# A change to a kernel

A Trainium2 kernel in raw Bass. Each change is traced through the code before it is run; then its result is given, and at the end why.

## The inputs

The reference program's inputs, by name, type and shape:

~~~text
L0_attn_a_x: float32 [8, 512, 128]
L0_attn_a_Wq: float32 [128, 128]
L0_attn_a_bq: float32 [128]
L0_attn_a_Wk: float32 [128, 128]
L0_attn_a_bk: float32 [128]
L0_attn_a_Wv: float32 [128, 128]
L0_attn_a_bv: float32 [128]
L0_attn_a_Wo: float32 [128, 128]
L0_attn_a_bo: float32 [128]
L0_attn_a_decay_param: float32 []
L0_attn_b_Wq: float32 [128, 128]
L0_attn_b_bq: float32 [128]
L0_attn_b_Wk: float32 [128, 128]
L0_attn_b_bk: float32 [128]
L0_attn_b_Wv: float32 [128, 128]
L0_attn_b_bv: float32 [128]
L0_attn_b_Wo: float32 [128, 128]
L0_attn_b_bo: float32 [128]
L0_attn_b_head_mask: float32 [16]
L0_ffn_centroids: float32 [8, 128]
L0_ffn_ln_g: float32 [8, 128]
L0_ffn_ln_b: float32 [8, 128]
L0_ffn_w1: float32 [8, 512, 128]
L0_ffn_b1: float32 [8, 512]
L0_ffn_w2: float32 [8, 128, 512]
L0_ffn_b2: float32 [8, 128]
~~~

## The kernel

This version passes the check below. Parts that the changes do not touch are left out, as marked.

~~~python
import concourse.bass as bass
from concourse import mybir
from contextlib import ExitStack
F32 = mybir.dt.float32
F32R = mybir.dt.float32r
I32 = mybir.dt.int32
ALU = mybir.AluOpType
ACT = mybir.ActivationFunctionType
AX = mybir.AxisListType
D = 128
B, S = 8, 512
C = S // 128
NT = B * C
E, F = 8, 512
FC = F // 128
TILES = NT + E - 1
H, HD = 16, 8
G = 4
SETS = H // G
# ... lines 20 to 24 left out
def wait(eng, sem, per, b):
    if isinstance(b, int) and b < 0:
        return
    eng.wait_ge(sem, per * (b + 1))
def at_least(eng, sem, value):
    if isinstance(value, int) and value <= 0:
        return
    eng.wait_ge(sem, value)
def apart(eng, sem, value, passed):
    if isinstance(value, int) and value <= 0:
        return
    eng.wait_ge(sem, value)
    eng.sem_inc(passed, 1)
class Round:
    def __init__(self, b, half, par):
        self.b, self.half, self.par = b, half, par
# ... lines 41 to 60 left out
def hybrid(nc, x_in, Wq_a, bq_a, Wk_a, bk_a, Wv_a, bv_a, Wo_a, bo_a, decay,
# ... lines 62 to 64 left out
    with ctx:
        def sb(name, shape, dt=F32, c=ctx):
            return c.enter_context(nc.sbuf_tensor(name, shape, dt))
        early = ExitStack()
        held = []
        def sem(name):
            if held is None:
                return ctx.enter_context(nc.semaphore(name))
            held.append(early.enter_context(nc.semaphore(name)))
            return held[-1]
        PS = ctx.enter_context(nc.psum_tensor("PS", [128, 8, 512], F32))
        bank = [PS[:, i, :] for i in range(8)]
        quad = [b_.rearrange("p (c d) -> p c d", c=C) for b_ in bank]
        sorted_x = nc.dram_tensor("sorted_x", [TILES * 128, D], F32, kind="Internal").ap()
        sorted_y = nc.dram_tensor("sorted_y", [TILES * 128, D], F32, kind="Internal").ap()
        dve_passed, pool_passed, sp_passed = (ctx.enter_context(nc.semaphore(n))
                                              for n in ("dve_passed", "pool_passed", "sp_passed"))
        X = sb("X", [128, NT, D])
        XH = sb("XH", [128, NT, D])
        AFF = sb("AFF", [128, NT, E])
# ... lines 85 to 92 stand in the diff
        ID = CON[:, 0:128]
        LOW = CON[:, 128:256]
# ... lines 95 to 102 left out
        ONES = sb("ONES", [128, 128])
# ... lines 104 to 107 left out
        WB = sb("WB", [128, 4, D])
        REP = sb("REP", [128, 4, D])
# ... lines 110 to 115 stand in the diff
            W1U = sb("W1U", [128, 2, F], c=c0)
            B1E = sb("B1E", [128, E, FC], c=c0)
            B1R = sb("B1R", [128, 2, FC, D], c=c0)
            B2R = sb("B2R", [128, E, D], c=c0)
            SM = sb("SMALL", [61, D], c=c0)
            HM = sb("HM", [1, H], c=c0)
            u_mask, u_maskv = sem("u_mask"), sem("u_maskv")
            WBN = sb("WBN", [128, 4, D], c=c0)
            DT = sb("DT", [128, 4], c=c0)
            u_con, u_small, u_w, u_rep, u_b2 = (sem("u_" + n) for n in ("con", "small", "w", "rep", "b2"))
            u_w1n = [sem(f"u_w1n{i}") for i in range(2)]
            u_w2n = [sem(f"u_w2n{i}") for i in range(2)]
            u_col, u_colv, u_wbt, u_wbv = sem("u_col"), sem("u_colv"), sem("u_wbt"), sem("u_wbv")
            u_w1t, u_w1u, u_w1g, u_w2t, u_w2v = (sem("u_" + n) for n in ("w1t", "w1u", "w1g", "w2t", "w2v"))
            u_b1, u_b1e, u_b1r, u_c2, u_c2v = (sem("u_" + n) for n in ("b1", "b1e", "b1r", "c2", "c2v"))
            u_dec, u_e, u_ones, u_zero, u_xz = (sem("u_" + n) for n in ("dec", "e", "ones", "zero", "xz"))
            ZERO = sb("ZERO", [128, D], c=c0)
            block = c0.enter_context(nc.Block())
            @block.sync
            def _(sp):
                sp.dma_start(CON[:, :], consts).then_inc(u_con, 16)
# ... lines 137 to 145 stand in the diff
                    wait(sp, u_w1t, 1, r.b - 2)
# ... lines 147 to 154 left out
                sp.dma_start(sorted_x.rearrange("(t p) d -> p t d", p=128),
                             ZERO[:, :][:, None, :].broadcast_to([128, TILES, D])).then_inc(u_xz, 16)
                sp.wait_ge(u_xz, 16)
            @block.scalar
            def _(act):
                for k, w in enumerate((Wq_a, Wk_a, Wv_a, Wo_a)):
                    act.dma_start(WA[:, k, :], w).then_inc(u_w, 16)
                for k, v in enumerate((bv_a, bo_a, bv_b, bo_b)):
                    act.dma_start(REP[:, k, :], v[None, :].broadcast_to([128, D])).then_inc(u_rep, 16)
                act.dma_start(B2R[:, :, :], b2[None, :, :].broadcast_to([128, E, D])).then_inc(u_b2, 16)
                act.dma_start(DT[:, 0:1], decay[None, :].broadcast_to([128, 1])).then_inc(u_rep, 16)
# ... lines 166 to 172 stand in the diff
                    act.wait_ge(u_w1t, r.b + 1)
                    wait(act, u_b1, 1, r.b - 2)
                    wait(act, u_w1g, 1, r.b - 2)
                    nc.scalar.copy(W1U[:, r.par, :], bank[r.par][:, :]).then_inc(u_w1u, 1)
                    act.wait_ge(u_w2t, r.b + 1)
                    nc.scalar.copy(W2T[:, ds(r.b, 1), :, :].rearrange("p e c d -> p (e c) d"),
                                   quad[2 + r.par]).then_inc(u_w2v, 1)
                rounds(act, 0, 2, 8, 7, take)
            @block.gpsimd
            def _(pool):
                nc.gpsimd.memset(ONES[:, :], 1.0).then_inc(u_ones, 1)
                pool.wait_ge(u_mask, 16)
                nc.gpsimd.tensor_copy(SM[0:1, :].rearrange("o (h d) -> o h d", h=H),
                                      HM[:, :, None].broadcast_to([1, H, HD])).then_inc(u_maskv, 1)
                nc.gpsimd.memset(ZERO[:, :], 0.0).then_inc(u_zero, 1)
            @block.vector
            def _(dve):
                dve.wait_ge(u_col, 1)
                nc.vector.tensor_copy(COL[:, :], bank[0][:, 0:61]).then_inc(u_colv, 1)
# ... lines 192 to 201 left out
                def fold(r):
# ... lines 203 to 213 left out
                    nc.vector.tensor_copy(B1R[:, r.par, :, :],
                                          b1e[:, :, None].broadcast_to([128, FC, D])).then_inc(u_b1r, 1)
# ... lines 216 to 224 left out
            def _(pe):
                pe.wait_ge(u_con, 16)
                pe.wait_ge(u_small, 128)
                pe.wait_ge(u_maskv, 1)
                nc.tensor.transpose(bank[0][:, 0:61], SM[:, :], ID[0:61, 0:61]).then_inc(u_col, 1)
# ... lines 230 to 234 left out
                pe.wait_ge(u_wbv, 2)
# ... lines 236 to 263 left out
        with ExitStack() as c1:
# ... lines 265 to 283 left out
            x_here = [sem(f"a_x_here{i}") for i in range(2)]
            (stats, aggr, veps, rstd, u_done, xbo, uT, uTv, q_mm, qv, qd, k_mm, ke, kr, kt, v_mm, vv,
             s_mm, sm, kT_mm, kp, U_mm, mem, r_mm, rtv, o_mm, x1, stats1, aggr1, chain1, rstd1, u1, base,
             u1T_mm, u1Tv, aff_mm, affv) = (sem("a_" + n) for n in (
                 "stats aggr veps rstd u xbo uT uTv q qv qd k ke kr kt v vv s sm kT kp U mem r rtv o x1 "
                 "stats1 aggr1 chain1 rstd1 u1 base u1T u1Tv aff affv").split())
            block = c1.enter_context(nc.Block())
            LO, HI, END = 3, 7, 9
            @block.sync
            def _(sp):
                def load(r):
                    wait(sp, x_here[r.par], 16, r.half - 1)
                    sp.dma_start(X[:, ds(C * r.b, C), :],
                                 x_in[ds(r.b, 1), :, :].rearrange("o (c p) d -> p (o c) d", p=128)
                                 ).then_inc(x_here[r.par], 16)
                rounds(sp, 0, 2, 8, 7, load)
            @block.vector
            def _(dve):
# ... lines 302 to 345 left out
                def step(t):
# ... lines 347 to 367 left out
                    if t.within(B):
# ... lines 369 to 374 left out
                        dve.wait_ge(v_mm, r.b + 1)
                        nc.vector.tensor_tensor(V[r.par][:, :, :], quad[3],
                                                BVA[:, None, :].broadcast_to([128, C, D]), ALU.add).then_inc(vv, 1)
# ... lines 378 to 390 left out
            def _(pool):
# ... lines 392 to 438 left out
            def _(act):
                def step(t):
                    if t.within(B):
                        r = t
                        act.wait_ge(uT, r.b + 1)
                        wait(act, v_mm, 1, r.b - 2)
                        nc.scalar.copy(UT[r.par][:, :], bank[0][:, :]).then_inc(uTv, 1)
                    if (t + -1).within(B):
# ... lines 447 to 449 left out
                        nc.scalar.mul(KP[r.par][:, :, :], quad[3], DEC[:, 128:129]).then_inc(kp, 1)
                    if t.within(B):
# ... lines 452 to 455 left out
                        nc.scalar.activation(QT[r.par][:, :], bank[1][:, :], ACT.Identity, bias=BQA).then_inc(qv, 1)
                        act.wait_ge(k_mm, r.b + 1)
                        wait(act, kt, 1, r.b - 2)
                        nc.scalar.activation(KE[r.par][:, :], bank[2][:, :], ACT.Exp, bias=BKA).then_inc(ke, 1)
                        nc.scalar.activation(KR[r.par][:, :], bank[2][:, :], ACT.Relu, bias=BKA).then_inc(kr, 1)
                    if (t + -1).within(B):
# ... lines 462 to 464 left out
                        nc.scalar.copy(RT[r.par][:, :], bank[5][:, :]).then_inc(rtv, 1)
                    if (t + -2).within(B):
# ... lines 467 to 469 left out
                        nc.scalar.copy(U1T[r.par][:, :], bank[0][:, :]).then_inc(u1Tv, 1)
                rounds(act, 0, LO, HI, END, step)
            @block.tensor
            def _(pe):
                def step(t):
# ... lines 475 to 519 left out
                    if f.within(B):
# ... lines 521 to 524 left out
                        i.then_inc(v_mm, 1)
# ... lines 526 to 553 left out
        if upto == 1:
            with ExitStack() as cd:
                dd = sem("dd")
                block = cd.enter_context(nc.Block())
                @block.sync
                def _(sp):
                    for k, t in enumerate((X[:, :, :], XH[:, :, :])):
                        sp.dma_start(dbg[k].rearrange("(t p) d -> p t d", p=128), t).then_inc(dd, 16)
                    sp.dma_start(dbg[2, :, 0:8].rearrange("(t p) d -> p t d", p=128), AFF[:, :, :]).then_inc(dd, 16)
                    sp.dma_start(dbg[2, 0:128, 8:72], W1T[:, 3, 0:64]).then_inc(dd, 16)
                    sp.dma_start(dbg[2, 128:256, 8:72], C2[:, 3, 0:64]).then_inc(dd, 16)
# ... lines 565 to 572 stand in the diff
                EQ = sb(f"EQ{tag}", [128, NT, E], c=c)
                KEY = sb(f"KEY{tag}", [128, NT, E], c=c)
# ... lines 575 to 588 left out
                amax, exd, onehot, counts, chain, pos = (sem(f"r{tag}_{n}") for n in
                                                         ("amax", "exd", "onehot", "counts", "chain", "pos"))
                idx_here, xs_here = sem(f"r{tag}_idx"), sem(f"r{tag}_xs")
                sent = [sem(f"r{tag}_sent{i}") for i in range(2)]
                block = c.enter_context(nc.Block())
                code = CODE[:, None, :].broadcast_to([128, NT, E])
                @block.vector
                def _(dve):
# ... lines 597 to 631 left out
                    link(nc.vector.tensor_tensor(CMP[:, :, :], ROW39[0:1, :, None].broadcast_to([1, TILES, E - 1]),
                                                 CUM[0:1, None, 0:E - 1].broadcast_to([1, TILES, E - 1]),
# ... lines 634 to 636 left out
                    dve.wait_ge(pos, 1)
                    def stage(r):
# ... lines 639 to 644 stand in the diff
                    nc.scalar.activation(EX[:, :], AM[:, :], ACT.Exp, scale=-1.0).then_inc(exd, 1)
                    def stage(r):
                        at_least(act, sent[r.par], 16 * C * r.half)
                        nc.scalar.copy(XS[r.par][:, :, :], XH[:, ds(C * r.b, C), :]).then_inc(xs_here, 1)
                    rounds(act, 0, 2, 8, 7, stage)
                @block.tensor
                def _(pe):
                    pe.wait_ge(onehot, 1)
                    oh = OH[:, :, :].rearrange("p e t -> p (e t)")
                    nc.tensor.matmul(bank[0][:, 0:E * NT], LOW, oh, start=True, stop=True)
                    nc.tensor.matmul(bank[1][:, 0:E * NT], ONES[:, :], oh, start=True, stop=True).then_inc(counts, 1)
                @block.gpsimd
                def _(pool):
                    def send(r):
                        pool.wait_ge(idx_here, r.b + 1)
                        apart(pool, xs_here, r.b + 1, pool_passed)
                        for c_ in range(C):
                            nc.gpsimd.indirect_dma_start(
                                sorted_x, bass.IndirectOffsetOnAxis(ap=IDX[r.par][:, c_:c_ + 1], axis=0),
                                XS[r.par][:, c_, :], None).then_inc(sent[r.par], 16)
                    rounds(pool, 0, 2, 8, 7, send)
# ... lines 666 to 672 stand in the diff
                XT = [sb(f"f{tag}_xt{i}", [128, 128], c=c) for i in range(NB)]
                HM = [sb(f"f{tag}_h{i}", [128, FC, 128], c=c) for i in range(NB)]
                Y = [sb(f"f{tag}_y{i}", [128, D], c=c) for i in range(NB)]
                x_in_ = [sem(f"f{tag}_xin{i}") for i in range(NB)]
                w_in = [sem(f"f{tag}_win{i}") for i in range(NB)]
                y_out = [sem(f"f{tag}_yout{i}") for i in range(NB)]
                xt_mm, xtv, h_mm, hv, y_mm, yv = (sem(f"f{tag}_" + n) for n in ("xt", "xtv", "h", "hv", "y", "yv"))
                XB, HB, YB = (0, 1, 0), (3, 4, 5), (2, 6, 7)
                block = c.enter_context(nc.Block())
# ... lines 682 to 696 left out
                def _(sp):
                    def load(t, use, k):
                        at_least(sp, xt_mm, t - 2)
                        sp.dma_start(XT_IN[k][:, :], sorted_x[ds(128 * t, 128), :]).then_inc(x_in_[k], 16)
                        e = expert(sp, t)
                        at_least(sp, h_mm, t - 2)
                        sp.dma_start(W1B[k][:, :], W1T[:, ds(e, 1), :].rearrange("p e f -> p (e f)")
                                     ).then_inc(w_in[k], 16)
                    tiles(sp, load, 0)
                @block.gpsimd
                def _(pool):
                    def store(t, use, k):
                        pool.wait_ge(yv, t + 1)
                        nc.gpsimd.dma_start(sorted_y[ds(128 * t, 128), :], Y[k][:, :]).then_inc(y_out[k], 16)
                    tiles(pool, store, 0)
                    for k in range(NB):
                        pool.wait_ge(y_out[k], 16 * TILES // NB)
                @block.scalar
                def _(act):
                    def step(t, use, k):
                        act.wait_ge(xt_mm, t + 1)
                        at_least(act, h_mm, t - 2)
                        nc.scalar.copy(XT[k][:, :], bank[XB[k]][:, 0:128]).then_inc(xtv, 1)
                    tiles(act, step, 0)
                @block.vector
                def _(dve):
                    def step(t, use, k):
                        z = back(t, use, k, 0)
                        if z:
                            e = expert(dve, z[0])
                            dve.wait_ge(h_mm, z[0] + 1)
                            at_least(dve, y_mm, z[0] - 2)
                            nc.vector.tensor_tensor(
                                HM[k][:, :, :], quad[HB[k]],
                                NB1[:, ds(e, 1), :].rearrange("p e c -> p (e c)")[:, :, None]
                                .broadcast_to([128, FC, 128]), ALU.max).then_inc(hv, 1)
                        z = back(t, use, k, 1)
                        if z:
                            e = expert(dve, z[0])
                            dve.wait_ge(y_mm, z[0] + 1)
                            at_least(dve, y_out[z[2]], 16 * z[1])
                            nc.vector.tensor_tensor(Y[z[2]][:, :], bank[YB[z[2]]][:, 0:D],
                                                    C2[:, ds(e, 1), :].rearrange("p e d -> p (e d)"),
                                                    ALU.add).then_inc(yv, 1)
                    tiles(dve, step, 1)
                @block.tensor
                def _(pe):
                    def step(t, use, k):
                        z = back(t, use, k, 0)
                        if z:
                            pe.wait_ge(x_in_[k], 16 * (use + 1))
                            at_least(pe, xtv, t - (0, 2, 1)[k])
                            nc.tensor.transpose(bank[XB[k]][:, 0:128], XT_IN[k][:, :], ID).then_inc(xt_mm, 1)
# ... lines 750 to 760 left out
                        if z:
# ... lines 762 to 765 left out
                            for f in range(FC):
                                m = nc.tensor.matmul(bank[YB[kk]][:, 0:D], HM[kk][:, f, :],
                                                     W2T[:, ds(e, 1), f, :].rearrange("p e d -> p (e d)"),
                                                     start=(f == 0), stop=(f == FC - 1))
                            m.then_inc(y_mm, 1)
                    tiles(pe, step, 2)
        def attention():
            with ExitStack() as c:
# ... lines 774 to 798 stand in the diff
                 u3T_mm, u3Tv, aff_mm, affv) = (sem("b_" + n) for n in (
                     "idx x2 xbo stats aggr veps rstd u2 u2T u2Tv q qf k kf q_parts k_parts "
                     "q_stack k_stack v vv mx_mm mx mh mhl ones_in s exps av o_v "
# ... lines 802 to 807 stand in the diff
                gath = [sem(f"b_gath{i}") for i in range(2)]
                O, MISC = bank[6], bank[7]
                MQ = quad[7]
                SLOTS = SETS * C
# ... lines 812 to 816 left out
                def misc_free(pe, t, k):
                    for back_ in range(1, 3 * SLOTS):
# ... lines 819 to 825 left out
                        at_least(pe, signal, per * r.b + s + 1)
                        return
                def m_slot(t, k):
                    return (t, 2 + k // C) if k < SLOTS // 2 else (t + 1, k // C - 2)
                FIRST, LO, HI, END = -2, 2, 6, 8
# ... lines 831 to 853 stand in the diff
                            r = t + ahead
                            if not r.within(B):
                                continue
                            if what == "q":
                                stack(r, QS, (QHI, QHI, QLO), q_parts, q_stack)
                            if what == "k":
                                stack(r, KS, (KHI, KLO, KHI), k_parts, k_stack)
# ... lines 861 to 876 stand in the diff
                                GA[r.par][:, c_, :], None, sorted_y,
                                bass.IndirectOffsetOnAxis(ap=IDX[r.par][:, c_:c_ + 1], axis=0)
                            ).then_inc(gath[r.par], 16)
                    def maxima(r, s):
                        pool.wait_ge(mx, SLOTS * G * r.b + C * G * (s + 1))
# ... lines 882 to 889 stand in the diff
                        wait(pool, u2, 1, r.b - 2)
# ... lines 891 to 894 left out
                    def rstd_out(r):
# ... lines 896 to 906 left out
                        op(tt[:, 6, :], tt[:, 5, :], EPS1, ALU.add)
# ... lines 908 to 914 stand in the diff
                        nc.gpsimd.tensor_tensor(lo[:, :], full[:, :], hi[:, :].bitcast(F32),
                                                ALU.subtract).then_inc(done, 1)
                    def step(t):
                        for k in range(SLOTS):
                            if k == 0 and (t + 2).within(B):
                                gather(t + 2)
                            if k == 2 and (t + -1).within(B):
                                r = t + -1
                                pool.wait_ge(otr_v, SETS * (r.b + 1))
                                wait(pool, att_mm, 1, r.b - 1)
                                nc.gpsimd.tensor_tensor(ATB[r.par][:, :, :], AT[r.par][:, :, :],
                                                        BVB[:, None, :].broadcast_to([128, C, D]),
                                                        ALU.add).then_inc(atb, 1)
# ... lines 928 to 941 left out
                            if k == 13 and (t + -1).within(B):
# ... lines 943 to 945 left out
                                nc.gpsimd.tensor_tensor(xb, xb, U3[r.par][:, :, :], ALU.add).then_inc(base, 1)
# ... lines 947 to 951 left out
                @block.vector
                def _(dve):
# ... lines 954 to 959 stand in the diff
                        dve.wait_ge(gath[r.par], 16 * C * (r.half + 1))
                        for c_ in range(C):
                            i = nc.vector.scalar_tensor_tensor(xs(r, c_), GA[r.par][:, c_, :],
                                                               ALPHA[:, ds(C * r.b + c_, 1)], xs(r, c_),
                                                               ALU.mult, ALU.add)
                        i.then_inc(x2, 1)
# ... lines 966 to 977 left out
                    def step(t):
                        for k in range(SLOTS):
# ... lines 980 to 982 left out
                            if r.within(B):
                                for g in range(G):
                                    n = SLOTS * G * r.b + C * G * s + G * (k % C) + g
                                    dve.wait_ge(mx_mm, n + 1)
# ... lines 987 to 990 left out
                            if what == "otr" and r.within(B):
                                n = SETS * r.b + s
                                rows = MQ.rearrange("p c (g a) -> p c g a", g=G)
                                dve.wait_ge(otr_mm, n + 1)
# ... lines 995 to 1001 stand in the diff
                                    ALU.mult).then_inc(otr_v, 1)
# ... lines 1003 to 1028 left out
                            if what == "aff" and r.within(B):
                                apart(dve, aff_mm, r.b + 1, dve_passed)
# ... lines 1031 to 1033 left out
                            if k == 4 and (t + 2).within(B):
                                add_ffn(t + 2)
# ... lines 1036 to 1042 stand in the diff
                                                                ALU.subtract, ALU.mult)
                                i.then_inc(u2, 1)
                    rounds(dve, FIRST, LO, HI, END, step)
                @block.scalar
                def _(act):
# ... lines 1048 to 1053 left out
                    def step(t):
                        for k in range(SLOTS):
                            if t.within(B):
                                r = t
                                for j in range(2):
                                    act.wait_ge(s_mm, 2 * SLOTS * r.b + 2 * k + j + 1)
                                    at_least(act, av, SLOTS * r.b + k - 1)
                                    nc.scalar.activation(P[k % 2][:, 2 * j:2 * j + 2, :], PS[:, 2 * j:2 * j + 2, :],
                                                         ACT.Exp, scale=SCALE).then_inc(exps, 1)
                            what, ahead, s = misc[k]
                            r = t + ahead
# ... lines 1065 to 1077 stand in the diff
                                    wait(act, q_parts, 1, r.b - 1)
                                    nc.scalar.activation(QF[:, :], MISC, ACT.Identity, bias=BQB).then_inc(qf, 1)
# ... lines 1080 to 1083 left out
                                if what == "v":
                                    act.wait_ge(v_mm, r.b + 1)
# ... lines 1086 to 1088 left out
                                if what == "att":
                                    act.wait_ge(att_mm, r.b + 1)
                                    wait(act, o_mm, 1, r.b - 1)
                                    nc.scalar.copy(ATT[r.par][:, :], MISC).then_inc(att_v, 1)
                                if what == "u3T":
                                    act.wait_ge(u3T_mm, r.b + 1)
                                    wait(act, aff_mm, 1, r.b - 1)
                                    nc.scalar.copy(U3T[r.par][:, :], MISC).then_inc(u3Tv, 1)
                            if k % C == 0:
                                r, s = (t, k // C - 1) if k else (t + -1, SETS - 1)
                                if r.within(B):
                                    n = SETS * r.b + s
                                    act.wait_ge(av, SLOTS * r.b + C * (s + 1))
                                    at_least(act, otr_mm, n - 1)
                                    nc.scalar.copy(OSB[s % 2][:, :], O).then_inc(o_v, 1)
                    rounds(act, FIRST, LO, HI, END, step)
                @block.tensor
                def _(pe):
                    pe.wait_ge(ones_in, 16 * 2 * G)
                    pe.wait_ge(vones, 1)
                    def products(r, k):
                        s, c_ = k // C, k % C
                        if c_ == 0:
                            at_least(pe, o_v, SETS * r.b + s)
                            if k == 0:
                                pe.wait_ge(vv, r.b + 1)
                        pe.wait_ge(exps, 2 * (SLOTS * r.b + k + 1))
# ... lines 1116 to 1119 left out
                    def step(t):
                        for k in range(SLOTS):
                            for j in range(2):
# ... lines 1123 to 1147 stand in the diff
                            if r.within(B):
                                misc_free(pe, t, k)
                                if what == "u2T":
# ... lines 1151 to 1153 left out
                                    i.then_inc(u2T_mm, 1)
# ... lines 1155 to 1160 left out
                                if what == "mt":
# ... lines 1162 to 1168 stand in the diff
                                    pe.wait_ge(u2Tv, r.b + 1)
                                    nc.tensor.matmul(MISC, WB[:, 0 if what == "q" else 1, :], U2T[r.par][:, :],
                                                     start=True, stop=True).then_inc(q_mm if what == "q" else k_mm, 1)
                                if what == "v":
# ... lines 1173 to 1175 left out
                                    i.then_inc(v_mm, 1)
                                if what == "att":
                                    pe.wait_ge(atb, r.b + 1)
# ... lines 1179 to 1203 left out
        def finish():
            with ExitStack() as c:
                IDX = [sb(f"z_IDX{i}", [128, C], I32, c=c) for i in range(2)]
                GA = [sb(f"z_GA{i}", [128, C, D], c=c) for i in range(2)]
                idx_here, done = sem("z_idx"), sem("z_done")
                gath = [sem(f"z_gath{i}") for i in range(2)]
                stored = sem("z_stored")
                block = c.enter_context(nc.Block())
                @block.gpsimd
                def _(pool):
                    def gather(r):
                        wait(pool, done, 1, r.b - 2)
                        apart(pool, idx_here, r.b + 1, pool_passed)
                        for c_ in range(C):
                            nc.gpsimd.indirect_dma_start(
                                GA[r.par][:, c_, :], None, sorted_y,
                                bass.IndirectOffsetOnAxis(ap=IDX[r.par][:, c_:c_ + 1], axis=0)
                            ).then_inc(gath[r.par], 16)
                    rounds(pool, 0, 2, 8, 7, gather)
                @block.vector
                def _(dve):
                    def index(r):
                        apart(dve, gath[r.par], 16 * C * r.half, dve_passed)
                        nc.vector.tensor_copy(IDX[r.par][:, :], POS[:, ds(C * r.b, C)]).then_inc(idx_here, 1)
                    def add(r):
                        if (r + 1).within(B):
                            index(r + 1)
                        dve.wait_ge(gath[r.par], 16 * C * (r.half + 1))
                        for c_ in range(C):
                            xs = X[:, ds(C * r.b + c_, 1), :].rearrange("p o d -> p (o d)")
                            i = nc.vector.scalar_tensor_tensor(xs, GA[r.par][:, c_, :],
                                                               ALPHA[:, ds(C * r.b + c_, 1)], xs,
                                                               ALU.mult, ALU.add)
                        i.then_inc(done, 1)
                    index(Round(0, 0, 0))
                    rounds(dve, 0, 1, 7, 7, add)
                @block.sync
                def _(sp):
                    def store(r):
                        sp.wait_ge(done, r.b + 1)
                        sp.dma_start(out[ds(r.b, 1), :, :].rearrange("o (c p) d -> p (o c) d", p=128),
                                     X[:, ds(C * r.b, C), :]).then_inc(stored, 16)
                    rounds(sp, 0, 2, 8, 7, store)
                    sp.wait_ge(stored, 16 * B)
        def dump(n, parts):
            with ExitStack() as cd:
                dd = sem("dd")
                cd.enter_context(nc.allow_non_contiguous_dma(reason="debug"))
                block = cd.enter_context(nc.Block())
                @block.sync
                def _(sp):
                    for o, i in parts:
                        sp.dma_start(o, i).then_inc(dd, 16)
                    sp.wait_ge(dd, 16 * len(parts))
        with nc.Block() as block:
            @block.gpsimd
            def _(pool):
                for s in held:
# ... lines 1262 to 1273 stand in the diff
        attention()
        if upto == 4:
# ... lines 1276 to 1283 stand in the diff
        'L0_attn_b_Wk', 'L0_attn_b_bk', 'L0_attn_b_Wv', 'L0_attn_b_bv', 'L0_attn_b_Wo', 'L0_attn_b_bo',
# ... lines 1285 to 1319 left out
~~~

## The check

Each version is built for the chip and then run in the instruction-level simulator with its race detector on. The run must end, and the outputs must be finite and agree with the reference within bounds. A version can fail by a data race, a semaphore race, a deadlock, NaN or inf, wrong values, a read of memory that it has not written, or a refusal by the build. The simulator fills memory that was never written with NaN and refuses most reads of bytes that still belong to an earlier tile. The race detector takes semaphore waits and drains, with what follows from them, as order. Queue order serves between TensorE's matmuls and transposes, except in the row-tile case below; on another engine it does not order a compute instruction's write after an earlier compute instruction's read, whatever the distance. It also counts as data races, when nothing orders them, two engines on one PSUM bank and 32-partition quadrant, reads included; two matmuls from different row tiles of one tiling mode into one bank and quadrant; and two Pool instructions in which different Q7 cores both read or both write the same 16 partitions, the cores being counted from each operand's start partition. A wait on an engine's compute instruction covers its earlier compute instructions. Most reads of SBUF or PSUM bytes last written under another tensor's name are refused, padding included.

## Change 1, to the kernel above

~~~diff
--- before.py
+++ after.py
@@ -85,8 +85,6 @@
         POS = sb("POS", [128, NT], I32)
         ALPHA = sb("ALPHA", [128, NT])
         TE = sb("TE", [1, TILES], I32)
-        W1T = sb("W1T", [128, E, F])
-        W2T = sb("W2T", [128, E, FC, D])
         NB1 = sb("NB1", [128, E, FC])
         C2 = sb("C2", [128, E, D])
         CON = sb("CON", [128, 1080])
@@ -110,6 +108,11 @@
         DEC = sb("DEC", [128, 129])
         DROW = sb("DROW", [128, 129])
         BVA, BOA, BVB, BOB = (REP[:, k, :] for k in range(4))
+        weights = ExitStack()
+        W1T = sb("W1T", [128, E, F], c=weights)
+        W2T = sb("W2T", [128, E, FC, D], c=weights)
+        w1_dram = nc.dram_tensor("w1_kept", [128, E * F], F32, kind="Internal").ap()
+        w2_dram = nc.dram_tensor("w2_kept", [128, E * F], F32, kind="Internal").ap()
         with ExitStack() as c0:
             W1N = sb("W1N", [128, 2, FC, D], c=c0)
             W2N = sb("W2N", [128, 2, F], c=c0)
@@ -137,9 +140,12 @@
                 sp.dma_start(HM[:, :], head_mask[None, :]).then_inc(u_mask, 16)
                 rows = [(ln_g, 1, 9), (ln_b, 9, 17), (b1.rearrange("e (c f) -> (e c) f", c=FC), 17, 49),
                         (cent, 49, 57), (bq_a[None, :], 57, 58), (bk_a[None, :], 58, 59),
-                        (bq_b[None, :], 59, 60), (bk_b[None, :], 60, 61)]
+                        ]
                 for src, a, z in rows:
                     sp.dma_start(SM[a:z, :], src).then_inc(u_small, 16)
+                for src, a in ((bq_b, 59), (bk_b, 60)):
+                    sp.dma_start(SM[a:a + 1, :].rearrange("o (g d s) -> o g d s", g=G, s=SETS),
+                                 src[None, :].rearrange("o (s g d) -> o g d s", g=G, s=SETS)).then_inc(u_small, 16)
                 for k, w in enumerate((Wq_b, Wk_b, Wv_b, Wo_b)):
                     sp.dma_start(WBN[:, k, :], w).then_inc(u_w, 16)
                 def load(r):
@@ -166,7 +172,10 @@
                 act.wait_ge(u_rep, 80)
                 nc.scalar.activation(DT[:, 1:2], DT[:, 0:1], ACT.Exp, scale=-1.0).then_inc(u_e, 1)
                 act.wait_ge(u_wbt, 1)
-                nc.scalar.copy(WB[:, 0:3, :], quad[1][:, 0:3, :]).then_inc(u_wbv, 1)
+                for k in range(2):
+                    nc.scalar.copy(WB[:, k, :].rearrange("p (g d s) -> p g s d", g=G, s=SETS),
+                                   quad[1][:, k, :].rearrange("p (s g d) -> p g s d", g=G, s=SETS))
+                nc.scalar.copy(WB[:, 2, :], quad[1][:, 2, :]).then_inc(u_wbv, 1)
                 act.wait_ge(u_colv, 1)
                 nc.scalar.mul(WB[:, 3, :], quad[1][:, 3, :], MASKH).then_inc(u_wbv, 1)
                 def take(r):
@@ -565,8 +574,9 @@
                     sp.dma_start(dbg[2, 256:384, 8:40], NB1[:, :, :].rearrange("p e c -> p (e c)")).then_inc(dd, 16)
                     sp.wait_ge(dd, 96)
             return
-        def route(tag):
+        def route(tag, W1T, W2T):
             with ExitStack() as c:
+                w_kept = sem(f"r{tag}_w")
                 AM = sb(f"AM{tag}", [128, NT], c=c)
                 EX = sb(f"EX{tag}", [128, NT], c=c)
                 EX1 = sb(f"EX1{tag}", [128, NT], c=c)
@@ -639,6 +649,12 @@
                         apart(dve, sent[r.par], 16 * C * r.half, dve_passed)
                         nc.vector.tensor_copy(IDX[r.par][:, :], POS[:, ds(C * r.b, C)]).then_inc(idx_here, 1)
                     rounds(dve, 0, 2, 8, 7, stage)
+                @block.sync
+                def _(sp):
+                    for kept, w in ((w1_dram, W1T[:, :, :].rearrange("p e f -> p (e f)")),
+                                    (w2_dram, W2T[:, :, :, :].rearrange("p e c d -> p (e c d)"))):
+                        sp.dma_start(*((kept, w) if tag == 1 else (w, kept))).then_inc(w_kept, 16)
+                    sp.wait_ge(w_kept, 32)
                 @block.scalar
                 def _(act):
                     act.wait_ge(amax, 1)
@@ -666,7 +682,7 @@
                     for i in range(2):
                         pool.wait_ge(sent[i], 16 * C * B // 2)
         NB = 3
-        def experts(tag):
+        def experts(tag, W1T, W2T):
             with ExitStack() as c:
                 XT_IN = [sb(f"f{tag}_x{i}", [128, D], c=c) for i in range(NB)]
                 W1B = [sb(f"f{tag}_w{i}", [128, F], c=c) for i in range(NB)]
@@ -774,25 +790,27 @@
                 def two(name, shape, dt=F32):
                     return [sb(f"b_{name}{i}", shape, dt, c=c) for i in range(2)]
                 IDX = two("IDX", [128, C], I32)
-                GA = two("GA", [128, C, D])
+                GA = [sb("b_GA", [128, C, D], c=c)] * 2
                 st, mv, st3, mv3 = two("st", [128, C, 6]), two("mv", [128, C, 2]), two("st3", [128, C, 6]), \
                     two("mv3", [128, C, 2])
                 tmp = two("tmp", [128, 8, C])
-                U2, U2T = two("U2", [128, C, D]), two("U2T", [128, S])
+                U2, U2T = [sb("b_U2", [128, C, D], c=c)] * 2, [sb("b_U2T", [128, S], c=c)] * 2
                 QF, KF = sb("b_QF", [128, S], c=c), sb("b_KF", [128, S], c=c)
                 QHI, QLO = sb("b_QHI", [128, S], F32R, c=c), sb("b_QLO", [128, S], F32R, c=c)
                 KHI, KLO = sb("b_KHI", [128, S], F32R, c=c), sb("b_KLO", [128, S], F32R, c=c)
-                QS, KS = two("QS", [128, SETS, S], F32R), two("KS", [128, SETS, S], F32R)
+                QS, KS = two("QS", [128, SETS, S], F32R), two("KS", [128, SETS, G, S], F32R)
+                ZERO = sb("b_ZERO", [G, S], c=c)
                 VA = two("VA", [128, C, H, AUG])
                 NM = two("NM", [128, SETS, C, G])
                 MH = two("MH", [128, SETS, C, G], F32R)
-                MHL = two("MHL", [128, SETS, C, G, 2])
+                MHL = two("MHL", [128, SETS, C, 2, G])
                 MTS = [sb(f"b_MTS{i}", [2 * G, S], F32R, c=c) for i in range(2)]
                 P = two("P", [128, G, S])
                 OSB = two("OSB", [128, S])
                 RC = two("RC", [128, C, G])
-                AT, ATB, ATT = two("AT", [128, C, D]), two("ATB", [128, C, D]), two("ATT", [128, S])
-                U3, U3T = two("U3", [128, C, D]), two("U3T", [128, S])
+                AT, ATB = [sb("b_AT", [128, C, D], c=c)] * 2, [sb("b_ATB", [128, C, D], c=c)] * 2
+                ATT, U3 = [sb("b_ATT", [128, S], c=c)] * 2, [sb("b_U3", [128, C, D], c=c)] * 2
+                U3T = [sb("b_U3T", [128, S], c=c)] * 2
                 (idx_here, x2, xbo, stats, aggr, veps, rstd, u2, u2T_mm, u2Tv, q_mm, qf, k_mm, kf, q_parts, k_parts,
                  q_stack, k_stack, v_mm, vv, mx_mm, mx, mh, mhl, ones_in, s_mm, exps, av, o_v,
                  otr_mm, rc, otr_v, atb, att_mm, att_v, o_mm, x3, stats3, aggr3, chain3, rstd3, u3, base,
@@ -802,6 +820,7 @@
                      "otr rc otr_v atb att att_v o x3 stats3 aggr3 chain3 rstd3 u3 base "
                      "u3T u3Tv aff affv").split())
                 mt_mm = sem("b_mt_mm")
+                k_zero, q_clear = sem("b_k_zero"), sem("b_q_clear")
                 q_hi, k_hi, vones, va_zero = sem("b_q_hi"), sem("b_k_hi"), sem("b_vones"), sem("b_va_zero")
                 mt_v = sem("b_mt_v")
                 mrow = [sem(f"b_mrow{s}") for s in range(SETS)]
@@ -831,23 +850,28 @@
                 block = c.enter_context(nc.Block())
                 @block.sync
                 def _(sp):
+                    sp.wait_ge(k_zero, 1)
                     for p in range(2):
                         for g in range(G):
-                            sp.dma_start(KS[p][32 * g + 24:32 * g + 26, :, :].bitcast(F32)
-                                         .rearrange("r s (c k) -> r (s c) k", c=C),
-                                         ONES[0:2, None, :].broadcast_to([2, SETS * C, 128])
-                                         ).then_inc(ones_in, 16)
+                            for s in range(SETS):
+                                sp.dma_start(KS[p][32 * g + 24:32 * g + 26, s, g, :].bitcast(F32)
+                                             .rearrange("r (c k) -> r c k", c=C),
+                                             ONES[0:2, None, :].broadcast_to([2, C, 128])).then_inc(ones_in, 16)
                     def stack(r, dst, parts, src_ready, done):
                         apart(sp, src_ready, r.b + 1, sp_passed)
-                        apart(sp, done, 16 * 3 * G * SETS * r.b, sp_passed)
+                        apart(sp, done, 16 * 3 * G * r.b, sp_passed)
                         apart(sp, s_mm, 2 * SLOTS * (r.b - 1), sp_passed)
                         for n, part in enumerate(parts):
                             for g in range(G):
+                                z = slice(32 * g + 8 * n, 32 * g + 8 * n + 8)
+                                to = dst[r.par][z, :, :] if dst is QS else dst[r.par][z, :, g, :]
+                                sp.dma_start(to.bitcast(F32), part[32 * g:32 * g + 32, :].bitcast(F32)
+                                             ).then_inc(done, 16)
+                        if dst is QS:
+                            for m in range(2):
                                 for s in range(SETS):
-                                    a = 32 * s + 8 * g
-                                    z = 32 * g + 8 * n
-                                    sp.dma_start(dst[r.par][z:z + 8, s, :].bitcast(F32),
-                                                 part[a:a + 8, :].bitcast(F32)).then_inc(done, 16)
+                                    sp.dma_start(QS[r.par][24 + m:128:32, s, :].bitcast(F32), ZERO[:, :]
+                                                 ).then_inc(q_clear, 16)
                     def step(t):
                         for k in range(SLOTS):
                             what, ahead, s = misc[k]
@@ -861,16 +885,17 @@
                             if what == "mt":
                                 n = SETS * r.b + s
                                 apart(sp, mt_v, n + 1, sp_passed)
-                                apart(sp, mrow[s], 16 * G * r.b, sp_passed)
-                                for g in range(G):
-                                    sp.dma_start(QS[r.par][32 * g + 24:32 * g + 26, s, :].bitcast(F32),
-                                                 MTS[s % 2][2 * g:2 * g + 2, :].bitcast(F32)
+                                apart(sp, mrow[s], 32 * r.b, sp_passed)
+                                at_least(sp, mx_mm, SLOTS * G * r.b + C * G * (s + 1))
+                                for m in range(2):
+                                    sp.dma_start(QS[r.par][24 + m:128:32, s, :].bitcast(F32),
+                                                 MTS[s % 2][G * m:G * m + G, :].bitcast(F32)
                                                  ).then_inc(mrow[s], 16)
                     rounds(sp, FIRST, LO, HI, END, step)
                 @block.gpsimd
                 def _(pool):
                     def gather(r):
-                        wait(pool, x2, 1, r.b - 2)
+                        wait(pool, x2, 1, r.b - 1)
                         apart(pool, idx_here, r.b + 1, pool_passed)
                         for c_ in range(C):
                             nc.gpsimd.indirect_dma_start(
@@ -882,8 +907,8 @@
                         apart(pool, mt_mm, SETS * (r.b - 2) + s + 1, pool_passed)
                         nc.gpsimd.tensor_copy(MH[r.par][:, s, :, :], NM[r.par][:, s, :, :]).then_inc(mh, 1)
                         apart(pool, mh, SETS * r.b + s + 1, pool_passed)
-                        nc.gpsimd.tensor_copy(MHL[r.par][:, s, :, :, 0], MH[r.par][:, s, :, :].bitcast(F32))
-                        nc.gpsimd.tensor_tensor(MHL[r.par][:, s, :, :, 1], NM[r.par][:, s, :, :],
+                        nc.gpsimd.tensor_copy(MHL[r.par][:, s, :, 0, :], MH[r.par][:, s, :, :].bitcast(F32))
+                        nc.gpsimd.tensor_tensor(MHL[r.par][:, s, :, 1, :], NM[r.par][:, s, :, :],
                                                 MH[r.par][:, s, :, :].bitcast(F32), ALU.subtract).then_inc(mhl, 1)
                     def rstd_in(r):
                         pool.wait_ge(aggr, r.b + 1)
@@ -908,7 +933,7 @@
                         op(tt[:, 3, :], tt[:, 6, :], MHALF, ALU.pow)
                         nc.gpsimd.tensor_tensor(tt[:, 7, :], tt[:, 3, :], tt[:, 2, :], ALU.mult).then_inc(rstd3, 1)
                     def parts(r, full, hi, lo, ready, stacked, first, done):
-                        wait(pool, stacked, 16 * 3 * G * SETS, r.b - 1)
+                        wait(pool, stacked, 16 * 3 * G, r.b - 1)
                         apart(pool, ready, r.b + 1, pool_passed)
                         nc.gpsimd.tensor_copy(hi[:, :], full[:, :]).then_inc(first, 1)
                         pool.wait_ge(first, r.b + 1)
@@ -954,6 +979,10 @@
                     for p in range(2):
                         i = nc.vector.memset(VA[p][:, :, :, :], 0.0)
                     i.then_inc(va_zero, 1)
+                    for p in range(2):
+                        nc.vector.memset(KS[p][:, :, :, :].bitcast(F32), 0.0)
+                        nc.vector.memset(QS[p][:, :, :].bitcast(F32), 0.0)
+                    nc.vector.memset(ZERO[:, :], 0.0).then_inc(k_zero, 1)
                     def xs(r, c_):
                         return X[:, ds(C * r.b + c_, 1), :].rearrange("p o d -> p (o d)")
                     def add_ffn(r):
@@ -995,7 +1024,7 @@
                                 nc.vector.reciprocal(RC[s % 2][:, :, :], rows[:, :, :, HD]).then_inc(rc, 1)
                                 dve.wait_ge(rc, n + 1)
                                 if s == 0:
-                                    wait(dve, atb, 1, r.b - 2)
+                                    wait(dve, atb, 1, r.b - 1)
                                 nc.vector.tensor_tensor(
                                     AT[r.par][:, :, 32 * s:32 * s + 32].rearrange("p c (g d) -> p c g d", g=G),
                                     rows[:, :, :, 0:HD], RC[s % 2][:, :, :, None].broadcast_to([128, C, G, HD]),
@@ -1036,7 +1065,7 @@
                             if k == 8 and (t + 2).within(B):
                                 r = t + 2
                                 dve.wait_ge(rstd, r.b + 1)
-                                wait(dve, u2T_mm, 1, r.b - 2)
+                                wait(dve, u2T_mm, 1, r.b - 1)
                                 for c_ in range(C):
                                     i = nc.vector.tensor_scalar(U2[r.par][:, c_, :], xs(r, c_),
                                                                 mv[r.par][:, c_, 0:1], tmp[r.par][:, 0, c_:c_ + 1],
@@ -1065,13 +1094,13 @@
                             if r.within(B):
                                 if what == "u2T":
                                     act.wait_ge(u2T_mm, r.b + 1)
-                                    wait(act, v_mm, 1, r.b - 2)
+                                    wait(act, v_mm, 1, r.b - 1)
                                     nc.scalar.copy(U2T[r.par][:, :], MISC).then_inc(u2Tv, 1)
                                 if what == "mt":
                                     n = SETS * r.b + s
                                     act.wait_ge(mt_mm, n + 1)
                                     sb_, rb = (s - 2, r.b) if s >= 2 else (s + 2, r.b - 1)
-                                    at_least(act, mrow[sb_], 16 * G * (rb + 1))
+                                    at_least(act, mrow[sb_], 32 * (rb + 1))
                                     nc.scalar.copy(MTS[s % 2][:, :], MISC[0:2 * G, :]).then_inc(mt_v, 1)
                                 if what == "q":
                                     act.wait_ge(q_mm, r.b + 1)
@@ -1123,25 +1152,24 @@
                                 if t.within(B):
                                     r, s, c_ = t, k // C, k % C
                                     if c_ == 0 and j == 0:
-                                        pe.wait_ge(mrow[s], 16 * G * (r.b + 1))
+                                        pe.wait_ge(mrow[s], 32 * (r.b + 1))
                                     at_least(pe, exps, 2 * (SLOTS * r.b + k) + j - 1)
                                     for g in (2 * j, 2 * j + 1):
-                                        i = nc.tensor.matmul(bank[g], KS[r.par][32 * g:32 * g + 26, s,
-                                                                                128 * c_:128 * c_ + 128],
-                                                             QS[r.par][32 * g:32 * g + 26, s, :],
-                                                             start=True, stop=True)
+                                        i = nc.tensor.matmul(bank[g], KS[r.par][:, s, g, 128 * c_:128 * c_ + 128],
+                                                             QS[r.par][:, s, :], start=True, stop=True)
                                     i.then_inc(s_mm, 1)
                                 r, s = m_slot(t, k)
                                 if r.within(B):
                                     if k == SLOTS // 2 and j == 0:
-                                        pe.wait_ge(q_stack, 16 * 3 * G * SETS * (r.b + 1))
-                                        pe.wait_ge(k_stack, 16 * 3 * G * SETS * (r.b + 1))
+                                        pe.wait_ge(q_stack, 16 * 3 * G * (r.b + 1))
+                                        pe.wait_ge(k_stack, 16 * 3 * G * (r.b + 1))
+                                        pe.wait_ge(q_clear, 16 * 2 * SETS * (r.b + 1))
                                     for g in (2 * j, 2 * j + 1):
                                         n = SLOTS * G * r.b + C * G * s + G * (k % C) + g
                                         at_least(pe, mx, n - 1)
                                         qt = 128 * (k % C)
-                                        nc.tensor.matmul(bank[4 + g % 2], QS[r.par][32 * g:32 * g + 24, s, qt:qt + 128],
-                                                         KS[r.par][32 * g:32 * g + 24, s, :],
+                                        nc.tensor.matmul(bank[4 + g % 2], QS[r.par][:, s, qt:qt + 128],
+                                                         KS[r.par][:, s, g, :],
                                                          start=True, stop=True).then_inc(mx_mm, 1)
                             what, ahead, s = misc[k]
                             r = t + ahead
@@ -1162,7 +1190,7 @@
                                     pe.wait_ge(mhl, SETS * r.b + s + 1)
                                     for c_ in range(C):
                                         i = nc.tensor.transpose(MQ[0:2 * G, c_, :],
-                                                                MHL[r.par][:, s, c_, :, :].rearrange("p g r -> p (g r)"),
+                                                                MHL[r.par][:, s, c_, :, :].rearrange("p m g -> p (m g)"),
                                                                 ID)
                                     i.then_inc(mt_mm, 1)
                                 if what in ("q", "k"):
@@ -1262,12 +1290,13 @@
                     pool.sem_clear(s)
         held = None
         early.close()
-        route(1)
+        route(1, W1T, W2T)
         if upto == 2:
             return dump(2, [(dbg[0], sorted_x[0:4096, :]), (dbg[1, :, 0:1].rearrange("(t p) o -> p (t o)", p=128), ALPHA[:, :]),
                             (dbg[1, 0:1, 64:103], TE[:, :].bitcast(F32)),
                             (dbg[2, :, 0:1].rearrange("(t p) o -> p (t o)", p=128), POS[:, :].bitcast(F32))])
-        experts(1)
+        experts(1, W1T, W2T)
+        weights.close()
         if upto == 3:
             return dump(3, [(dbg[0], sorted_y[0:4096, :]), (dbg[1, 0:896], sorted_y[4096:, :]),
                             (dbg[2, :, 0:1].rearrange("(t p) o -> p (t o)", p=128), POS[:, :].bitcast(F32))])
@@ -1276,8 +1305,10 @@
             return dump(4, [(dbg[k].rearrange("(t p) d -> p t d", p=128), t) for k, t in
                             enumerate((X[:, :, :], XH[:, :, :]))] +
                         [(dbg[2, :, 0:8].rearrange("(t p) d -> p t d", p=128), AFF[:, :, :])])
-        route(2)
-        experts(2)
+        W1T = sb("W1T2", [128, E, F])
+        W2T = sb("W2T2", [128, E, FC, D])
+        route(2, W1T, W2T)
+        experts(2, W1T, W2T)
         finish()
 _INS = ['L0_attn_a_x', 'L0_attn_a_Wq', 'L0_attn_a_bq', 'L0_attn_a_Wk', 'L0_attn_a_bk', 'L0_attn_a_Wv',
         'L0_attn_a_bv', 'L0_attn_a_Wo', 'L0_attn_a_bo', 'L0_attn_a_decay_param', 'L0_attn_b_Wq', 'L0_attn_b_bq',
~~~

### Trace

**Step 1. Inventory, in diff order.**
- W1T and W2T leave the lasting set and go into `weights`. DRAM `w1_kept` and `w2_kept` are new.
- Setup: `bq_b` and `bk_b` are loaded in (g d s) order, and WB columns 0 and 1 are permuted the same way (bank 1 to WB).
- `route` takes the weights, with a new sync body and a new semaphore `w_kept`.
- `experts` takes the weights.
- Attention: GA, U2, U2T, AT, ATB, ATT, U3, U3T become single. KS gains a G dimension, ZERO is new, and MHL is reordered.
- Semaphores `k_zero` and `q_clear` are new.
- Sync: ones go per (p, g, s). Stacking uses 12 DMAs per call. Rows 24 and 25 of QS are cleared, and `mrow` counts 32 per round.
- Pool, vector and ScalarE waits move from `r.b - 2` to `r.b - 1`. There are memsets of KS, QS and ZERO.
- Scores and maxima are now matmuls over all 128 rows.
- The tail closes `weights` and allocates W1T2 and W2T2.

**Step 2. Setup biases.** Is `u_small` still 128? `rows` now has 6 entries, and the loop over `((bq_b, 59), (bk_b, 60))` adds 2. That is 8 × 16 = 128, which `pe.wait_ge(u_small, 128)` expects. Element (s, g, d) of the source goes to position 32g + 4d + s. The source's last step is 32 elements, so it is slow but addressable.

**Step 3. WB.** Each copy has free dimensions g, s, d of 4, 4, 8. The source steps are 8, 32, 1 and the target steps 32, 1, 4. ScalarE reads PSUM and writes SBUF, both legal. The two `u_wbv` increments remain, on the third copy and on the mul, and a wait on the third covers the first two. Output partition 32g + 4d + s therefore holds feature 32s + 8g + d, matching the bias row that `BQB` should read. The definition of `BQB` is left out.

**Step 4. Keeping the weights.** In `route(1)` two DMAs read W1T and W2T, and `sp.wait_ge(w_kept, 32)` covers both. In `route(2)` the pair is swapped, so W1T2 and W2T2 are written and the same wait precedes the end of the block. The semaphore carries the tag, so each starts at 0. `experts(2)` reads under the names just written. `experts(1)` finishes before `weights.close()`.

**Step 5. Space in attention.** KS grows from 16 KiB to 64 KiB and ZERO adds 2 KiB. The weights give back 32 KiB and eight single buffers give back 16 KiB, so the net is +2 KiB. Printed tensors, with AUG taken as 32, sum to about 156,600 bytes for attention plus about 50,700 lasting. That is 207,300 against about 212,800. Some declarations are left out, so the total is incomplete, but nothing printed exceeds the limit.

**Step 6. Stacking.** For n = 1, g = 2, `z` is partitions 72 to 79 and the source is partitions 64 to 95. Source partition 64 + 4d + s maps to (d, s), and the target is [8, 4, 512] with dim 0 the partition. Counts: 3 × 4 DMAs × 16 = 192 per round. `16 * 3 * G` = 192 in the sync guard, the pool guard and both PE waits. The two sides differ in shape but hold equal element counts. The Trainium skill does not say that shapes must match.

**Step 7. QS rows 24 and 25.** Could maxima over 128 rows read old values there? The q stack clears them with 8 DMAs, 128 per round, and PE waits `16 * 2 * SETS * (r.b + 1)`, again 128 per round. Round 0 gives 128 and round 7 gives 1024. The clears follow `apart(sp, s_mm, 2 * SLOTS * (r.b - 1), ...)`, so scores of round r−2 have finished reading. The real maxima go in after `at_least(sp, mx_mm, ...)`, when set s's maxima matmuls are complete.

Can q_clear increments of round r help PE's wait for round r−1? `q_parts` of round r descends from the PE's q matmul of round r. U2 for r is produced at k = 8 of t = r−2, so that matmul follows PE's wait at k = 8 of t = r−2. The printed chain orders them.

**Step 8. Zero fill.** DVE memsets both KS, both QS, then ZERO with `.then_inc(k_zero, 1)`. Sync waits for it before any DMA. Rows 26 to 31 and the other groups' rows of KS are therefore written before any read, and those zeros keep other groups out of the sum.

**Step 9. Ones rows of KS.** Who fills them, and who waits? The loops are now p in 2, g in 4, s in 4, so 32 DMAs, each `.then_inc(ones_in, 16)`, reaching 512. The consumer is the opening of the tensor body:
`pe.wait_ge(ones_in, 16 * 2 * G)`
That is 16 × 2 × 4 = 128, and no hunk touches it. The old loop issued 8 DMAs, exactly 128.

Now 128 can be met by any eight full DMAs, or by a mixture of engine increments from many of the 32. The DMA page of the Trainium skill says that completion is not FIFO per issuing engine, and that an intermediate semaphore value does not tell which bytes have landed. Sync does not wait between these DMAs. So the wait can be met by different sets of increments.

**Step 10. Does another wait cover the ones?** PE later waits for `q_stack`, `k_stack` and `q_clear`. Those are other DMAs issued later on the same queue, and their completion covers the ones DMAs only on the SDMA engines they share. No printed sync wait names `ones_in`. The first maxima matmul, for r = 0 at t = −1, k = 8, reads `KS[r.par][:, s, g, :]` including rows 32g + 24 and 32g + 25. DMAs wrote those rows.

**Step 11. Single buffers.** GA: the gather for r waits `x2` ≥ r, so the add of r−1 is done. U2 waits `u2T_mm` ≥ r, and U2T waits `v_mm` ≥ r, the last PE reader. AT waits `atb` ≥ r at s = 0. ATB waits `att_mm` ≥ r, ATT waits `o_mm` ≥ r, and U3T waits `aff_mm` ≥ r. The lines writing U3 are left out, so its reuse cannot be judged. That is all later than step 9.

**Step 12. mrow and MHL.** Two DMAs per set give 32 per round. PE, ScalarE and sync all use 32. MTS partition 4m + g matches MHL's (m g) order, and `24 + m:128:32` gives rows 24+m, 56+m, 88+m, 120+m, one per g.

**Step 13. Weighing.** Setup, `route(1)` and `experts(1)` show no fault. Attention opens with PE waiting for 128 of 512 unordered increments. The semaphore fault is met at that wait on every schedule. The forecast is a semaphore race on `ones_in`.

Verdict before the run: it fails with a semaphore race (chance of passing: 4 in 100).

### Result

The version was refused by the build.

~~~text
ValueError: Your last dimension for in_L0_attn_b_bq ap.ap=[[1, 32], [32, 4]] isn't contiguous! This results in O(n) DMAs for 1 element each. Fix or silence with `dma_start(..., allow_slow_non_contiguous=True)` or `with nc.allow_non_contiguous_dma(reason=...)`, which add [1, 1] padding
  line 1348, in kernel: hybrid(nc, *args, out)
  line 137, in hybrid: @block.sync
  line 147, in _: sp.dma_start(SM[a:a + 1, :].rearrange("o (g d s) -> o g d s", g=G, s=SETS),
~~~

## Trying a fix

The build refuses the `in_L0_attn_b_bq` side of the setup DMA at line 147: its pattern `[[1, 32], [32, 4]]` ends in 4 elements, 32 apart. The change's `"o (s g d) -> o g d s"` moves `s` last; `g` and `d` merge into 32 at step 1. The same loop does this to `bk_b`. Reordering the target instead would only put a step of 4 there. The repair needs contiguous DMAs and a reorder by an engine: both biases go to partitions 0 and 1, Pool permutes them, and two row DMAs fill rows 59 and 60. Step 9's fault also stands: `ones_in` gets 2 × 4 × 4 × 16 = 512, but PE waits for 128, so that wait needs the factor `SETS`.

~~~diff
--- before.py
+++ after.py
@@ -123,4 +123,7 @@
             SM = sb("SMALL", [61, D], c=c0)
             HM = sb("HM", [1, H], c=c0)
+            BQKN = sb("BQKN", [2, D], c=c0)
+            BQKP = sb("BQKP", [2, D], c=c0)
+            u_bn, u_bp = sem("u_bn"), sem("u_bp")
             u_mask, u_maskv = sem("u_mask"), sem("u_maskv")
             WBN = sb("WBN", [128, 4, D], c=c0)
@@ -144,7 +147,9 @@
                 for src, a, z in rows:
                     sp.dma_start(SM[a:z, :], src).then_inc(u_small, 16)
-                for src, a in ((bq_b, 59), (bk_b, 60)):
-                    sp.dma_start(SM[a:a + 1, :].rearrange("o (g d s) -> o g d s", g=G, s=SETS),
-                                 src[None, :].rearrange("o (s g d) -> o g d s", g=G, s=SETS)).then_inc(u_small, 16)
+                for k, v in enumerate((bq_b, bk_b)):
+                    sp.dma_start(BQKN[k:k + 1, :], v[None, :]).then_inc(u_bn, 16)
+                sp.wait_ge(u_bp, 1)
+                for k in range(2):
+                    sp.dma_start(SM[59 + k:60 + k, :], BQKP[k:k + 1, :]).then_inc(u_small, 16)
                 for k, w in enumerate((Wq_b, Wk_b, Wv_b, Wo_b)):
                     sp.dma_start(WBN[:, k, :], w).then_inc(u_w, 16)
@@ -194,4 +199,7 @@
                 nc.gpsimd.tensor_copy(SM[0:1, :].rearrange("o (h d) -> o h d", h=H),
                                       HM[:, :, None].broadcast_to([1, H, HD])).then_inc(u_maskv, 1)
+                pool.wait_ge(u_bn, 32)
+                nc.gpsimd.tensor_copy(BQKP[:, :].rearrange("o (g d s) -> o g d s", g=G, s=SETS),
+                                      BQKN[:, :].rearrange("o (s g d) -> o g d s", g=G, s=SETS)).then_inc(u_bp, 1)
                 nc.gpsimd.memset(ZERO[:, :], 0.0).then_inc(u_zero, 1)
             @block.vector
@@ -1134,5 +1142,5 @@
                 @block.tensor
                 def _(pe):
-                    pe.wait_ge(ones_in, 16 * 2 * G)
+                    pe.wait_ge(ones_in, 16 * 2 * G * SETS)
                     pe.wait_ge(vones, 1)
                     def products(r, k):
~~~

Every bias DMA now moves whole rows. Sync waits for Pool, and Pool only for DMAs issued earlier, so no cycle forms; `u_small` still reaches 128. The two new tensors add 1 KiB in setup, where space is ample. The 512 wait covers all ones DMAs. What remains are faults hidden so far: the stack DMAs with sides [8, 4, 512] and [32, 512], the space in attention, and guards of `U3` in left-out lines. A pass is somewhat likelier than not. Chance of passing: 60 in 100.

The patched version passed the check.

The run confirms that whole-row bias loads, with the reorder on Pool, pass the build and the check; the patched version was not run on a chip. It cures the refusal rather than permitting the refused pattern. The reorder by an engine was a choice and not a need: the message also offers to permit the pattern. No run tested the `ones_in` hunk alone. Sync now stops at `sp.wait_ge(u_bp, 1)` before the `WBN` loads, and could issue those first.

## Why change 1 failed

The rule is that in raw Bass, as here, the builder refuses a DMA whose last dimension is not contiguous unless the kernel allows it. It comes from the message; the DMA page of the Trainium skill supports the cost, since it says that such a last dimension lowers to one descriptor per element. Before the change `bq_b[None, :]` and `bk_b[None, :]` went in as rows in their own order, so both sides stepped 1.

On a chip. The build refuses this version, so no program exists and nothing reaches a chip.

The trace in hindsight. Step 2 went wrong. It worked out that "the source's last step is 32 elements" and closed with "slow but addressable", assuming that an addressable pattern also builds. The printed kernel gave a sign before the run: `dump` enters `nc.allow_non_contiguous_dma(reason="debug")` before its DMAs, so the builder has a check that needs permission, and nothing printed around the new loads grants it. Since the build comes before the run, this refusal comes before any race can be reported.

Steps 9 and 10 found a real mismatch between the ones DMAs and PE's wait. The patched version does not have it, as its wait is multiplied by `SETS`. What the checker would have reported for it is not known, since no version with only that fault was run.

Step 13's "Setup, `route(1)` and `experts(1)` show no fault" is false for setup. Step 5 compared its incomplete total with about 212,800 bytes; its sum rests on a guessed `AUG`, so it settled nothing about space. Its lasting part is also miscounted: the printed lasting tensors, without W1T and W2T, come to about 48,400 bytes per partition, not 50,700. The patched version passed, so attention fits, and the stack DMAs of step 6, with sides of different shapes, are accepted.

To carry over. When a change rearranges or slices an operand of a `dma_start`, work out the step of the last dimension on both sides; if it is not 1, look for `allow_non_contiguous_dma` or `allow_slow_non_contiguous=True` around that DMA before going on to semaphores.
